# A change to a kernel

A Trainium2 kernel in raw Bass. Each change is traced through the code before it is run; then its result is given, and at the end why.

## The inputs

From the reference program:

~~~python
kernel_name = 'mk_conv_seq_d1_conv_nchw256_r2_e01132'
_drawn_inputs = setup_inputs
def setup_inputs(seed: int=0):
    np.random.seed(seed)
    _w = jnp.asarray
    def _rec_inputs():
        import jax
        import jax.numpy as jnp
        _gk = jax.random.key(seed)
        x = 7.22e-05 + 1 * jax.random.normal(jax.random.fold_in(_gk, 1), (8, 128, 32, 32), jnp.float32)
        return x
    x = _rec_inputs()
    def _L0_conv_setup():
        import jax, jax.numpy as jnp
        import numpy as np
        B, C, CI, H, W = (8, 128, 64, 32, 32)
        key = jax.random.key(seed)
        ks = jax.random.split(key, 8)
        s = 0.05
        return {'x': jax.random.normal(ks[0], (B, C, H, W), dtype=jnp.float32), 'Wq': jax.random.normal(ks[1], (CI, C), dtype=jnp.float32) * s, 'bq': jax.random.normal(ks[2], (CI,), dtype=jnp.float32) * s, 'Wk': jax.random.normal(ks[3], (CI, C), dtype=jnp.float32) * s, 'bk': jax.random.normal(ks[4], (CI,), dtype=jnp.float32) * s, 'Wv': jax.random.normal(ks[5], (C, C), dtype=jnp.float32) * s, 'bv': jax.random.normal(ks[6], (C,), dtype=jnp.float32) * s, 'gamma': jnp.zeros((1,), dtype=jnp.float32) + 0.5}
    _L0_conv_all = _L0_conv_setup()
    _L0_conv_in = {k: v for k, v in _L0_conv_all.items() if k in ('Wq', 'bq', 'Wk', 'bk', 'Wv', 'bv', 'gamma')}
    del _L0_conv_all
    return {'x': x, 'L0_conv_Wq': _L0_conv_in['Wq'], 'L0_conv_bq': _L0_conv_in['bq'], 'L0_conv_Wk': _L0_conv_in['Wk'], 'L0_conv_bk': _L0_conv_in['bk'], 'L0_conv_Wv': _L0_conv_in['Wv'], 'L0_conv_bv': _L0_conv_in['bv'], 'L0_conv_gamma': _L0_conv_in['gamma']}
def setup_inputs(seed=0):
    import zlib
    import numpy as np
    out = dict(_drawn_inputs(seed))
    spreads = {}
    factors = {'L0_conv_bq': 4.162, 'L0_conv_bk': 8.0}
    for name, (base, spread) in spreads.items():
        noise = np.random.default_rng([zlib.crc32(name.encode()), seed]).standard_normal(out[name].shape)
        drawn = base * np.exp(spread * noise) if base else spread * noise
        out[name] = jnp.asarray(drawn.astype(out[name].dtype))
    for name, factor in factors.items():
        out[name] = (out[name] * factor).astype(out[name].dtype)
    return out
~~~

## The kernel

This version passes the check below. Parts that the changes do not touch are left out, as marked.

~~~python
from contextlib import ExitStack
import concourse.bass as bass
import concourse.mybir as mybir
BATCHES = 8
CHANNELS = 128
HEAD = 64
PIXELS = 32 * 32
TILE = 128
CHUNK = 512
HALVES = PIXELS // CHUNK
TILES = PIXELS // TILE
CHUNK_TILES = CHUNK // TILE
HALF_TILES = CHUNK_TILES // 2
STEPS = HALVES * TILES
ALL_STEPS = BATCHES * STEPS
CHUNKS = BATCHES * HALVES
MAXES = 2 * CHUNK_TILES
VCOLS = 2 * CHANNELS + 2
AHEAD = 2
LAG = 2
RING = 8
# ... lines 22 to 31 stand in the diff
        return [(1, 2 * s), (1, 2 * s + 1)]
    if s < 12:
        return [(2, 2 * (s - 7)), (2, 2 * (s - 7) + 1)] if 7 <= s < 11 else []
    chunk = (s + 12) // TILES
    return [(chunk, (s + 12) % TILES)] if chunk < CHUNKS else []
# ... lines 37 to 55 stand in the diff
              for job in [("mx", c, i) for c, i in max_jobs(s)] + side_jobs(s)]
PLACE = {job: n for n, job in enumerate(WORK_ORDER)}
def bank_of(job):
    return PLACE[job] % 2
def job_before(job):
# ... lines 61 to 67 stand in the diff
    return MAXES * chunk + i + 1
def half_count(n, h):
    return HALVES * (n - 1) + h + 1
def loads(n, each=1):
    return 16 * each * ((n + 1) // 2 if n % 2 else n // 2)
def wait(engine, semaphore, count):
    if count > 0:
        engine.wait_ge(semaphore, count)
def attention_program(nc, x, Wq, bq, Wk, bk, Wv, bv, gamma, out):
# ... lines 77 to 84 left out
    with ExitStack() as ctx:
        def sbuf(name, shape, dtype):
            return ctx.enter_context(nc.sbuf_tensor(name, shape, dtype))
        def psum(name, shape, dtype):
            return ctx.enter_context(nc.psum_tensor(name, shape, dtype))
        def sem(name):
            return ctx.enter_context(nc.semaphore(name))
        identity = sbuf("identity", [128, 128], fp32)
        identity_r = sbuf("identity_r", [128, 128], fp32r)
# ... lines 94 to 101 stand in the diff
        b_qk = sbuf("b_qk", [2 * HEAD, 1], fp32)
        b_kk = sbuf("b_kk", [2 * HEAD, 1], fp32)
        b_qq = sbuf("b_qq", [2 * HEAD, 1], fp32)
        exp_of_identity = sbuf("exp_of_identity", [128, 1], fp32)
        b_v = sbuf("b_v", [CHANNELS, 1], fp32)
# ... lines 107 to 114 stand in the diff
        q_hihi = [sbuf(f"q_hihi{p}", [128, PIXELS], fp32r) for p in range(2)]
        k_hilo = [sbuf(f"k_hilo{p}", [128, PIXELS], fp32r) for p in range(2)]
        q_lomax = [sbuf(f"q_lomax{p}", [128, PIXELS], fp32r) for p in range(2)]
        k_hione = [sbuf(f"k_hione{p}", [128, PIXELS], fp32r) for p in range(2)]
        values = [sbuf(f"values{p}", [TILE, TILES, VCOLS], fp32r) for p in range(2)]
        values_b = [sbuf(f"values_b{p}", [TILE, TILES, CHANNELS + 2], bf16) for p in range(2)]
        neg_max = sbuf("neg_max", [TILE, 2, TILES], fp32)
        neg_max_r = sbuf("neg_max_r", [TILE, TILES], fp32r)
        weight = sbuf("weight", [TILE, RING, CHUNK], fp32)
        weight_hi = sbuf("weight_hi", [TILE, RING, CHUNK], fp32r)
        weight_lo = sbuf("weight_lo", [TILE, RING, CHUNK], bf16)
        low_sum = sbuf("low_sum", [TILE, CHUNK_TILES, CHANNELS + 1], fp32)
        total = sbuf("total", [TILE, CHUNK_TILES, CHANNELS + 1], fp32)
        one_over = sbuf("one_over", [TILE, CHUNK_TILES], fp32)
        scaled = sbuf("scaled", [TILE, CHUNK_TILES, CHANNELS], fp32)
        y_sb = sbuf("y_sb", [CHANNELS, HALVES, CHUNK], fp32)
        scores = psum("scores", [TILE, 2, CHUNK], fp32)
        sums = psum("sums", [TILE, CHUNK_TILES, CHUNK], fp32)
        work = psum("work", [128, 2 * CHUNK], fp32)
        w_qk_loaded = sem("w_qk_loaded")
        biases_loaded = sem("biases_loaded")
        rest_loaded = sem("rest_loaded")
        first_x_loaded = [sem(f"first_x_loaded{h}") for h in range(HALVES)]
        x_loaded = [sem(f"x_loaded{i}") for i in range(IMAGES)]
        spread_mx = [sem(f"spread_mx{p}") for p in range(2)]
        spread_rest = [sem(f"spread_rest{p}") for p in range(2)]
# ... lines 141 to 147 stand in the diff
        scaled_done = sem("scaled_done")
        w_turned = sem("w_turned")
        first_done = sem("first_done")
        qk_done = sem("qk_done")
        v_done = sem("v_done")
# ... lines 153 to 166 stand in the diff
        low_sum_done = sem("low_sum_done")
        max_rows_done = sem("max_rows_done")
        w_ready = sem("w_ready")
        b_ready = sem("b_ready")
        first_lo_done = sem("first_lo_done")
        qk_lo_done = sem("qk_lo_done")
        v_lo_done = sem("v_lo_done")
        neg_max_done = sem("neg_max_done")
        neg_max_r_done = sem("neg_max_r_done")
        weight_lo_done = sem("weight_lo_done")
        sums_freed = sem("sums_freed")
# ... lines 178 to 181 left out
        def bank(i):
            return work[:, i * CHUNK:(i + 1) * CHUNK]
        def chunk(h):
            return slice(h * CHUNK, (h + 1) * CHUNK)
        def tile(t):
            return slice(t * TILE, (t + 1) * TILE)
        def tiles_of_half(half):
            return range(half * HALF_TILES, (half + 1) * HALF_TILES)
        def tiles_slice(half):
            return slice(half * HALF_TILES, (half + 1) * HALF_TILES)
        def half_columns(half):
            return slice(half * HALF_TILES * TILE, (half + 1) * HALF_TILES * TILE)
        def quarter(half):
            return slice(half * CHUNK_TILES, (half + 1) * CHUNK_TILES)
        def image(n):
            return x_sb[:, n % IMAGES]
        def by_tiles(place):
            return place.rearrange("p (t c) -> p t c", c=CHANNELS)
        def wait_x(engine, n):
            if n > 0:
                engine.wait_ge(x_loaded[n % IMAGES], 16 * (n // IMAGES + (n % IMAGES > 0)))
            else:
                for h in range(HALVES):
# ... lines 205 to 215 stand in the diff
                sp.dma_start(image(n), x_dram[n]).then_inc(x_loaded[n % IMAGES], 16)
            def spread(n):
                p = n % 2
                sp.wait_ge(qk_hi_done, half_count(n, HALVES - 1))
                wait(sp, scores_done, STEPS * (n - 1))
                sp.dma_start(k_hilo[p][0:HEAD, :].bitcast(fp32), qk_hi[HEAD:2 * HEAD, :].bitcast(fp32)).then_inc(spread_mx[p], 16)
                sp.dma_start(q_hihi[p][0:HEAD, :].bitcast(fp32), qk_hi[0:HEAD, :].bitcast(fp32)).then_inc(spread_mx[p], 16)
                sp.dma_start(q_hihi[p][HEAD:2 * HEAD, :].bitcast(fp32), qk_hi[0:HEAD, :].bitcast(fp32)).then_inc(spread_mx[p], 16)
                sp.wait_ge(qk_lo_done, half_count(n, HALVES - 1))
                sp.dma_start(k_hilo[p][HEAD:2 * HEAD, :].bitcast(fp32), qk_lo[HEAD:2 * HEAD, :].bitcast(fp32)).then_inc(spread_mx[p], 16)
                sp.dma_start(q_lomax[p][0:HEAD, :].bitcast(fp32), qk_lo[0:HEAD, :].bitcast(fp32)).then_inc(spread_rest[p], 16)
                sp.dma_start(k_hione[p][0:HEAD, :].bitcast(fp32), qk_hi[HEAD:2 * HEAD, :].bitcast(fp32)).then_inc(spread_rest[p], 16)
            def store_y(c):
                sp.wait_ge(y_done, c + 1)
                sp.dma_start(out_dram[c // HALVES][:, chunk(c % HALVES)], y_sb[:, c % HALVES]).then_inc(y_stored[c % HALVES], 16)
            sp.dma_start(w_qk[HEAD:2 * HEAD, :], Wk).then_inc(w_qk_loaded, 16)
            sp.dma_start(x_sb[:, 0, chunk(0)], x_dram[0][:, chunk(0)]).then_inc(first_x_loaded[0], 16)
            for half in range(2):
                sp.dma_start(b_qq[half * HEAD:(half + 1) * HEAD, :],
                             bq.rearrange("(p a) -> p a", a=1)).then_inc(biases_loaded, 16)
            sp.dma_start(x_sb[:, 0, chunk(1)], x_dram[0][:, chunk(1)]).then_inc(first_x_loaded[1], 16)
            sp.dma_start(w_v[:, :], Wv).then_inc(rest_loaded, 16)
            sp.dma_start(b_v[:, :], bv.rearrange("(p a) -> p a", a=1)).then_inc(rest_loaded, 16)
            sp.dma_start(gamma_col[:, :], gamma.rearrange("(p a) -> p a", a=1).broadcast_to([128, 1])).then_inc(rest_loaded, 16)
# ... lines 240 to 242 left out
            for b in range(BATCHES):
# ... lines 244 to 247 left out
                if b + 2 < BATCHES:
                    spread(b + 2)
                store_y(2 * b)
            for half in range(2):
                cols = half_columns(half)
                sp.wait_ge(y_done, CHUNKS + half)
                sp.dma_start(out_dram[BATCHES - 1][:, chunk(1)][:, cols], y_sb[:, 1, cols]).then_inc(last_stored, 16)
            sp.wait_ge(y_stored[0], 16 * BATCHES)
            sp.wait_ge(y_stored[1], 16 * (BATCHES - 1))
            sp.wait_ge(last_stored, 16 * 2)
        @block.gpsimd
        def _(pool):
            pool.memset(identity[:, :], 0.0).then_inc(pool_setup, 1)
            pool.wait_ge(pool_setup, 1)
            pool.affine_select(out=identity[:, :], in_=identity[:, :], compare_op=ALU.not_equal, fill=1.0,
                               base=0, pattern=[[-1, 128]], channel_multiplier=1).then_inc(pool_setup, 1)
            pool.wait_ge(pool_setup, IDENTITY_MADE)
            pool.tensor_scalar(identity_r[:, :], identity[:, :], 0.0, 1.0, ALU.add, ALU.mult).then_inc(pool_setup, 1)
            pool.memset(low_sum[:, :, CHANNELS:CHANNELS + 1], 0.0).then_inc(pool_setup, 1)
            made = IDENTITY_MADE + 2
            for p in range(2):
                pool.wait_ge(pool_setup, made)
                pool.memset(values[p][:, :, 2 * CHANNELS:VCOLS].bitcast(fp32), 1.0).then_inc(pool_setup, 1)
                pool.memset(values_b[p][:, :, CHANNELS:CHANNELS + 2], 1.0).then_inc(pool_setup, 1)
                pool.wait_ge(pool_setup, made + 2)
                pool.memset(q_lomax[p][HEAD:128, :].bitcast(fp32), 0.0).then_inc(pool_setup, 1)
                pool.memset(k_hione[p][HEAD:128, :].bitcast(fp32), 0.0).then_inc(pool_setup, 1)
# ... lines 275 to 288 stand in the diff
                pool.tensor_tensor(values[0][:, quarter(half), 0:CHANNELS], v_first[:, half],
                                   values[0][:, quarter(half), CHANNELS:2 * CHANNELS], ALU.subtract).then_inc(first_v_lo_done, 1)
            def short_values(n, half):
                pool.wait_ge(v_hi_done, HALVES * n + half + 1)
                pool.tensor_scalar(values_b[n % 2][:, quarter(half), 0:CHANNELS],
                                   values[n % 2][:, quarter(half), CHANNELS:2 * CHANNELS].bitcast(fp32), 0.0, 1.0,
# ... lines 295 to 301 stand in the diff
                pool.wait_ge(one_over_done, c + 1)
# ... lines 303 to 317 stand in the diff
                    low_weights(s + 1)
                if k == 3 and b > 0:
# ... lines 320 to 329 stand in the diff
                name, n, i = job
                if name == "mx":
                    pe.wait_ge(neg_max_done, max_count(n, i))
                elif name == "qk":
                    pe.wait_ge(qk_lo_done, half_count(n, i))
                elif name == "v":
                    pe.wait_ge(v_lo_done, half_count(n, i))
                elif name == "mt":
                    pe.wait_ge(max_rows_done, n + 1)
                elif name == "out":
                    pe.wait_ge(y_done, n + 1)
# ... lines 341 to 355 stand in the diff
                                     start=True, stop=True)
                last.then_inc(v_done, 1)
            def max_scores(n, t, h, place):
                p = n % 2
                pe.matmul(place, q_hihi[p][:, tile(t)], k_hilo[p][:, chunk(h)], start=True, stop=True).then_inc(mx_done, 1)
            def turn_max(c, place):
                for t in range(CHUNK_TILES):
                    at = (c % HALVES) * CHUNK_TILES + t
                    last = pe.transpose(place[0:1, tile(t)].bitcast(fp32r), neg_max_r[:, at:at + 1], identity_r[:, :])
                last.then_inc(mt_done, 1)
            def turn_out(its, place):
                for it in its:
                    last = pe.transpose(place[:, tile(it)], scaled[:, it], identity[:, :])
                last.then_inc(out_turned, 1)
            def do_max(c, i):
                n, h = divmod(c, HALVES)
                if n > 0 and h == 0 and i == 0:
                    pe.wait_ge(spread_mx[n % 2], loads(n, SPREAD_MX))
                max_scores(n, h * CHUNK_TILES + i // 2, i % 2, take_bank(("mx", c, i)))
            def do_job(job):
                name, n, i = job
                place = take_bank(job)
                if name == "qk":
                    project_qk(n, i, place)
                elif name == "v":
                    wait_x(pe, n)
                    project_v(n, i, place)
                elif name == "mt":
                    pe.wait_ge(neg_max_r_done, n + 1)
                    turn_max(n, place)
                elif name == "out":
                    pe.wait_ge(scaled_done, n + 1)
                    turn_out(range(CHUNK_TILES), place)
            def score_tile(s):
                b, k = divmod(s, STEPS)
                h, j, p = k // TILES, k % TILES, b % 2
                if j == 0:
                    pe.wait_ge(max_rows_done, HALVES * b + h + 1)
                if k == 0 and b > 0:
                    pe.wait_ge(spread_rest[p], loads(b, SPREAD_REST))
                wait(pe, weight_hi_done, s - 1)
# ... lines 397 to 403 stand in the diff
                if h == 0 and j % CHUNK_TILES == 0:
                    half = j // CHUNK_TILES
                    if b == 0:
# ... lines 407 to 437 stand in the diff
            pe.wait_ge(pool_setup, IDENTITY_MADE)
            keep_busy(WARM_UP[0], sums[:, 0])
            pe.wait_ge(w_qk_loaded, 2 * 16)
            pe.transpose(bank(0)[:, 0:128], w_qk[:, :], identity[:, :]).then_inc(w_turned, 1)
            keep_busy(WARM_UP[1], sums[:, 0])
            def project_first(name):
                h = int(name[1])
                place = scores[:, h] if name[0] == "k" else bank(h)
                pe.wait_ge(first_x_loaded[h], 16)
                pe.matmul(place, (w_kk_t if name[0] == "k" else w_qq_t)[:, :].rearrange("c a m -> c (a m)"),
                          x_sb[:, 0, chunk(h)], start=True, stop=True).then_inc(first_done, 1)
# ... lines 449 to 473 stand in the diff
                score_tile(s)
            for s in range(ALL_STEPS + LAG):
                if s + AHEAD < ALL_STEPS:
                    score_tile(s + AHEAD)
                if s < ALL_STEPS:
# ... lines 479 to 485 stand in the diff
            for half in range(2):
                pe.wait_ge(last_scaled, half + 1)
                turn_out(tiles_of_half(half), scores[:, half])
        @block.scalar
        def _(act):
            act.dma_start(w_qk[0:HEAD, :], Wq).then_inc(w_qk_loaded, 16)
            for half in range(2):
                act.dma_start(b_kk[half * HEAD:(half + 1) * HEAD, :],
                              bk.rearrange("(p a) -> p a", a=1)).then_inc(biases_loaded, 16)
            act.wait_ge(pool_setup, IDENTITY_MADE)
            act.activation(exp_of_identity[:, :], identity[:, 0:1], ACT.Exp)
            def round_qk(n, h, place):
                act.wait_ge(qk_done, half_count(n, h))
                if h == 0 and n > 1:
# ... lines 500 to 510 stand in the diff
                               ACT.Copy).then_inc(v_hi_done, 1)
            def write_max_rows(c, place):
                n, h = divmod(c, HALVES)
                act.wait_ge(mt_done, c + 1)
                act.activation(q_lomax[n % 2][HEAD:HEAD + 1, chunk(h)], place[0:1, :], ACT.Copy).then_inc(max_rows_done, 1)
            def do_job(job):
                name, n, i = job
                if name == "qk":
                    round_qk(n, i, bank(bank_of(job)))
                elif name == "v":
                    round_v(n, i, bank(bank_of(job)))
                elif name == "mt":
                    write_max_rows(n, bank(bank_of(job)))
            def exponentials(s):
                r = s % RING
                act.wait_ge(scores_done, s + 1)
# ... lines 527 to 533 stand in the diff
                wait(act, sums_freed, 2 * (c - 1) + half + 1)
                act.activation(low_sum[:, tiles_slice(half), 0:CHANNELS], sums[:, tiles_slice(half), 0:CHANNELS],
                               ACT.Copy).then_inc(low_sum_done, 1)
            act.wait_ge(biases_loaded, 4 * 16)
            for i, name in enumerate(FIRST):
                h = int(name[1])
                act.wait_ge(first_done, i + 1)
                if name[0] == "k":
# ... lines 542 to 573 stand in the diff
        def _(dve):
            def rest_of_qk(n, h, place):
                dve.wait_ge(qk_hi_done, half_count(n, h))
                dve.scalar_tensor_tensor(qk_lo[:, chunk(h)], place, b_qk[:, :], qk_hi[:, chunk(h)],
                                         ALU.add, ALU.subtract).then_inc(qk_lo_done, 1)
            def rest_of_v(n, half, place):
                dve.wait_ge(v_hi_done, HALVES * n + half + 1)
                dve.tensor_tensor(values[n % 2][:, quarter(half), 0:CHANNELS], by_tiles(place),
                                  values[n % 2][:, quarter(half), CHANNELS:2 * CHANNELS], ALU.subtract).then_inc(v_lo_done, 1)
            def maximum(t, h, place):
                dve.reduce_max(neg_max[:, h, t:t + 1], place, AX.X, negate=True).then_inc(neg_max_done, 1)
            def round_max(c):
                cols = quarter(c % HALVES)
                dve.wait_ge(neg_max_done, MAXES * (c + 1))
                wait(dve, mt_done, c - 1)
                dve.tensor_tensor(neg_max_r[:, cols], neg_max[:, 0, cols], neg_max[:, 1, cols],
                                  ALU.min).then_inc(neg_max_r_done, 1)
            def finish(c, place):
                n, h = divmod(c, HALVES)
                dve.wait_ge(out_turned, c + 1)
                dve.wait_ge(pool_setup, SETUP_MADE)
                wait(dve, y_stored[h], 16 * n)
                dve.scalar_tensor_tensor(y_sb[:, h], place, gamma_bv[:, :], image(n)[:, chunk(h)],
                                         ALU.add, ALU.add).then_inc(y_done, 1)
            def do_max(c, i):
                n, h = divmod(c, HALVES)
                dve.wait_ge(mx_done, max_count(c, i))
                maximum(h * CHUNK_TILES + i // 2, i % 2, bank(bank_of(("mx", c, i))))
                if i == MAXES - 1:
                    round_max(c)
            def do_job(job):
                name, n, i = job
                if name == "qk":
                    rest_of_qk(n, i, bank(bank_of(job)))
                elif name == "v":
                    rest_of_v(n, i, bank(bank_of(job)))
                elif name == "out":
                    finish(n, bank(bank_of(job)))
# ... lines 612 to 618 stand in the diff
                dve.wait_ge(low_sum_done, 2 * c + half + 1)
                if half == 0:
                    wait(dve, scaled_done, c)
                dve.tensor_tensor(total[:, its], sums[:, its, CHANNELS:2 * CHANNELS + 1], low_sum[:, its],
                                  ALU.add).then_inc(sums_freed, 1)
            def invert(c, first, last):
                its = slice(first * HALF_TILES, (last + 1) * HALF_TILES)
                dve.wait_ge(sums_freed, 2 * c + last + 1)
                dve.reciprocal(one_over[:, its], total[:, its, CHANNELS]).then_inc(one_over_done, 1)
            def turned_twice(cols):
                return bank(0)[:, cols].rearrange("c (a m) -> c a m", a=1).broadcast_to([CHANNELS, 2, HEAD])
            dve.wait_ge(w_turned, 1)
            dve.tensor_copy(w_kk_t[:, :], turned_twice(slice(HEAD, 2 * HEAD))).then_inc(w_ready, 1)
            dve.tensor_copy(w_qq_t[:, :], turned_twice(slice(0, HEAD))).then_inc(w_ready, 1)
            dve.tensor_copy(w_qk_t[:, :], bank(0)[:, 0:2 * HEAD]).then_inc(w_ready, 1)
# ... lines 634 to 665 stand in the diff
                    for job in side_jobs(s - 1):
                        do_job(job)
                for c, i in max_jobs(s):
                    do_max(c, i)
                if s + 1 < ALL_STEPS and low_on_dve(s + 1):
                    low_weights(s + 1)
                if s >= LAG and (s - LAG) % TILES == TILES - 1:
                    c = (s - LAG) // TILES
# ... lines 674 to 679 left out
            for half in range(2):
# ... lines 681 to 683 left out
                for it in tiles_of_half(half):
                    done = dve.tensor_scalar(scaled[:, it], total[:, it, 0:CHANNELS], one_over[:, it:it + 1],
                                             1.0, ALU.mult, ALU.mult)
                done.then_inc(last_scaled, 1)
            n, h = divmod(c, HALVES)
            dve.wait_ge(y_stored[h], 16 * n)
            for half in range(2):
                dve.wait_ge(out_turned, c + half + 1)
                cols = half_columns(half)
                dve.scalar_tensor_tensor(y_sb[:, h, cols], scores[:, half, cols], gamma_bv[:, :],
                                         image(n)[:, chunk(h)][:, cols], ALU.add, ALU.add).then_inc(y_done, 1)
_INS = ["x", "L0_conv_Wq", "L0_conv_bq", "L0_conv_Wk", "L0_conv_bk", "L0_conv_Wv", "L0_conv_bv", "L0_conv_gamma"]
_OUT = (BATCHES, CHANNELS, 32, 32)
def kernel(**inputs):
# ... lines 698 to 702 left out
    for name in _INS:
        a = np.ascontiguousarray(inputs[name])
        arrays[f"in_{name}"] = a
        args.append(nc.dram_tensor(f"in_{name}", a.shape, mybir.dt.from_np(a.dtype), kind="ExternalInput").ap())
    args.append(nc.dram_tensor("out_0", _OUT, mybir.dt.float32, kind="ExternalOutput").ap())
# ... lines 708 to 710 left out
~~~

## The check

Each version is built for the chip and then run in the instruction-level simulator with its race detector on. The run must end, and the outputs must be finite and agree with the reference within bounds. A version can fail by a data race, a semaphore race, a deadlock, NaN or inf, wrong values, a read of memory that it has not written, or a refusal by the build. The simulator fills memory that was never written with NaN and refuses most reads of bytes that still belong to an earlier tile.

## Change 1, to the kernel above

~~~diff
--- before.py
+++ after.py
@@ -22,10 +22,12 @@
 IMAGES = 4
 IDENTITY_MADE = 2
 SETUP_MADE = 15
-WARM_UP = (14, 4)
+WARM_UP = (14, 4, 6)
 FIRST = ["k0", "q0", "k1", "q1"]
-FIRST_LO = ["k0", "k1", "q0", "q1"]
+FIRST_LO = ["k0", "k1"]
 DVE_LOW = (0, 4, 8, 13, 15)
+ALL_ON_POOL = 8
+BURST = 4
 SPREAD_MX, SPREAD_REST = 4, 2
 def max_jobs(s):
     if s < 4:
@@ -37,19 +39,19 @@
 def side_jobs(s):
     b, k = divmod(s, STEPS)
     jobs = []
-    if b == 0 and k in (0, 1):
-        jobs.append(("qk", 1, k))
+    if k == 1 and b > 0:
+        jobs.append(("v", b, 1))
     if k == 4:
         jobs.append(("mt", 2 * b + 1, 0))
-    if k == 5 and b > 0:
+    if k == 6 and b > 0:
         jobs.append(("out", 2 * b - 1, 0))
-    if k in (6, 9) and b + 1 < BATCHES:
-        jobs.append(("v", b + 1, (6, 9).index(k)))
-    if k in (10, 11) and b + 2 < BATCHES:
-        jobs.append(("qk", b + 2, k - 10))
+    if k in (7, 11) and b + 2 < BATCHES:
+        jobs.append(("qk", b + 2, (7, 11).index(k)))
+    if k == 9 and b + 1 < BATCHES:
+        jobs.append(("v", b + 1, 0))
     if k == 12 and b + 1 < BATCHES:
         jobs.append(("mt", 2 * b + 2, 0))
-    if k == 13:
+    if k == 14:
         jobs.append(("out", 2 * b, 0))
     return jobs
 WORK_ORDER = [job for s in range(ALL_STEPS)
@@ -61,7 +63,7 @@
     n = PLACE[job] - 2
     return WORK_ORDER[n] if n >= 0 else None
 def low_on_dve(s):
-    return s % STEPS in DVE_LOW
+    return s >= ALL_ON_POOL and s % STEPS in DVE_LOW
 def low_count(s):
     return sum(low_on_dve(i) == low_on_dve(s) for i in range(s + 1))
 def max_count(chunk, i):
@@ -94,8 +96,6 @@
         w_qk = sbuf("w_qk", [2 * HEAD, CHANNELS], fp32)
         w_v = sbuf("w_v", [CHANNELS, CHANNELS], fp32)
         w_qk_t = sbuf("w_qk_t", [CHANNELS, 2 * HEAD], fp32)
-        w_qk_hi = sbuf("w_qk_hi", [CHANNELS, 2 * HEAD], fp32r)
-        w_qk_lo = sbuf("w_qk_lo", [CHANNELS, 2 * HEAD], fp32r)
         w_v_t = sbuf("w_v_t", [CHANNELS, CHANNELS], fp32)
         w_kk_t = sbuf("w_kk_t", [CHANNELS, 2, HEAD], fp32)
         w_qq_t = sbuf("w_qq_t", [CHANNELS, 2, HEAD], fp32)
@@ -107,8 +107,7 @@
         gamma_col = sbuf("gamma_col", [128, 1], fp32)
         gamma_bv = sbuf("gamma_bv", [128, 1], fp32)
         x_sb = sbuf("x_sb", [CHANNELS, IMAGES, PIXELS], fp32)
-        x_hi = sbuf("x_hi", [CHANNELS, PIXELS], fp32r)
-        x_lo = sbuf("x_lo", [CHANNELS, PIXELS], fp32r)
+        q_first = sbuf("q_first", [HEAD, HALVES, CHUNK], fp32)
         v_first = sbuf("v_first", [TILE, HALVES, CHUNK_TILES, CHANNELS], fp32)
         qk_hi = sbuf("qk_hi", [2 * HEAD, PIXELS], fp32r)
         qk_lo = sbuf("qk_lo", [2 * HEAD, PIXELS], fp32r)
@@ -141,7 +140,7 @@
         last_stored = sem("last_stored")
         y_stored = [sem(f"y_stored{h}") for h in range(HALVES)]
         pool_setup = sem("pool_setup")
-        x_lo_done = sem("x_lo_done")
+        first_q_lo_done = sem("first_q_lo_done")
         first_v_lo_done = sem("first_v_lo_done")
         values_b_done = sem("values_b_done")
         weight_lo_pool_done = sem("weight_lo_pool_done")
@@ -153,14 +152,15 @@
         mx_done = sem("mx_done")
         mt_done = sem("mt_done")
         scores_done = sem("scores_done")
-        sums_step = sem("sums_step")
+        hi_step = sem("hi_step")
+        burst_done = sem("burst_done")
         sums_done = sem("sums_done")
         out_turned = sem("out_turned")
         first_hi_done = sem("first_hi_done")
         first_ones_done = sem("first_ones_done")
+        first_q_done = sem("first_q_done")
         first_v_done = sem("first_v_done")
         w_v_ready = sem("w_v_ready")
-        x_hi_done = sem("x_hi_done")
         qk_hi_done = sem("qk_hi_done")
         v_hi_done = sem("v_hi_done")
         weight_hi_done = sem("weight_hi_done")
@@ -205,11 +205,11 @@
                     engine.wait_ge(first_x_loaded[h], 16)
         def wait_low(engine, s):
             engine.wait_ge(weight_lo_done if low_on_dve(s) else weight_lo_pool_done, low_count(s))
-        def wait_summed(engine, s):
-            if s >= 0 and s % TILES == TILES - 1:
-                engine.wait_ge(sums_done, 2 * (s + 1) // TILES)
+        def wait_lo_summed(engine, s):
+            if s >= 0 and s % TILES >= TILES - BURST:
+                engine.wait_ge(sums_done, 2 * (s // TILES + 1))
             elif s >= 0:
-                engine.wait_ge(sums_step, s + 1 - (s + 1) // TILES)
+                engine.wait_ge(burst_done, s // TILES + 1)
         @block.sync
         def _(sp):
             def load_x(n):
@@ -275,14 +275,15 @@
                 pool.wait_ge(pool_setup, made + 4)
                 pool.memset(k_hione[p][HEAD:HEAD + 1, :].bitcast(fp32), 1.0).then_inc(pool_setup, 1)
                 made += 5
+            for h in range(HALVES):
+                pool.wait_ge(first_hi_done, FIRST.index(f"q{h}") + 1)
+                pool.wait_ge(first_q_done, h + 1)
+                pool.tensor_tensor(q_lomax[0][0:HEAD, chunk(h)], q_first[:, h], q_hihi[0][0:HEAD, chunk(h)],
+                                   ALU.subtract).then_inc(first_q_lo_done, 1)
             pool.wait_ge(pool_setup, made)
             pool.wait_ge(rest_loaded, 3 * 16)
             pool.tensor_scalar(gamma_bv[:, :], b_v[:, :], gamma_col[:, :], 1.0, ALU.mult, ALU.mult).then_inc(pool_setup, 1)
             pool.wait_ge(pool_setup, SETUP_MADE)
-            def rest_of_x(n, h):
-                pool.wait_ge(x_hi_done, half_count(n, h))
-                pool.tensor_tensor(x_lo[:, chunk(h)], image(n)[:, chunk(h)], x_hi[:, chunk(h)],
-                                   ALU.subtract).then_inc(x_lo_done, 1)
             def first_v_rest(half):
                 pool.wait_ge(first_v_done, half + 1)
                 pool.wait_ge(v_hi_done, half + 1)
@@ -295,7 +296,7 @@
                                    ALU.add, ALU.mult).then_inc(values_b_done, 1)
             def low_weights(s):
                 pool.wait_ge(weight_hi_done, s + 1)
-                wait_summed(pool, s - RING)
+                wait_lo_summed(pool, s - RING)
                 r = s % RING
                 pool.tensor_tensor(weight_lo[:, r], weight[:, r], weight_hi[:, r], ALU.subtract).then_inc(weight_lo_pool_done, 1)
             def scale(c):
@@ -303,15 +304,9 @@
                 wait(pool, out_turned, c)
                 by = one_over[:, :].rearrange("p (t a) -> p t a", a=1).broadcast_to([TILE, CHUNK_TILES, CHANNELS])
                 pool.tensor_tensor(scaled[:, :], total[:, :, 0:CHANNELS], by, ALU.mult).then_inc(scaled_done, 1)
-            pool.wait_ge(w_ready, 3)
-            pool.tensor_scalar(w_qk_hi[:, :], w_qk_t[:, :], 0.0, 1.0, ALU.add, ALU.mult).then_inc(pool_setup, 1)
-            pool.wait_ge(pool_setup, SETUP_MADE + 1)
-            pool.tensor_tensor(w_qk_lo[:, :], w_qk_t[:, :], w_qk_hi[:, :], ALU.subtract).then_inc(pool_setup, 1)
             for half in range(HALVES):
                 first_v_rest(half)
                 short_values(0, half)
-            for h in range(HALVES):
-                rest_of_x(1, h)
             for s in range(ALL_STEPS):
                 b, k = divmod(s, STEPS)
                 if s + 1 < ALL_STEPS and not low_on_dve(s + 1):
@@ -320,10 +315,10 @@
                     scale(2 * b - 1)
                 if k == 11:
                     scale(2 * b)
-                if k in (7, 10) and b + 1 < BATCHES:
-                    short_values(b + 1, (7, 10).index(k))
-                if k in (8, 9) and b + 2 < BATCHES:
-                    rest_of_x(b + 2, k - 8)
+                if k == 2 and b > 0:
+                    short_values(b, 1)
+                if k == 10 and b + 1 < BATCHES:
+                    short_values(b + 1, 0)
         @block.tensor
         def _(pe):
             def wait_read_out(job):
@@ -341,15 +336,13 @@
             def take_bank(job):
                 held = job_before(job)
                 if held is None:
-                    pe.wait_ge(first_lo_done, FIRST_LO.index(f"q{bank_of(job)}") + 1)
+                    pe.wait_ge(first_q_done, bank_of(job) + 1)
                 else:
                     wait_read_out(held)
                 return bank(bank_of(job))
             def project_qk(n, h, place):
-                pe.wait_ge(x_lo_done, half_count(n, h))
-                pe.matmul(place, w_qk_hi[:, :], x_hi[:, chunk(h)], start=True, stop=False)
-                pe.matmul(place, w_qk_lo[:, :], x_hi[:, chunk(h)], start=False, stop=False)
-                pe.matmul(place, w_qk_hi[:, :], x_lo[:, chunk(h)], start=False, stop=True).then_inc(qk_done, 1)
+                wait_x(pe, n)
+                pe.matmul(place, w_qk_t[:, :], image(n)[:, chunk(h)], start=True, stop=True).then_inc(qk_done, 1)
             def project_v(n, half, place):
                 for t in range(CHUNK_TILES):
                     last = pe.matmul(place[:, tile(t)], image(n)[:, tile(half * CHUNK_TILES + t)], w_v_t[:, :],
@@ -397,7 +390,7 @@
                 pe.matmul(scores[:, s % 2], k_hilo[p][:, tile(j)], q_hihi[p][:, chunk(h)], start=True, stop=False)
                 pe.matmul(scores[:, s % 2], k_hione[p][:, tile(j)], q_lomax[p][:, chunk(h)],
                           start=False, stop=True).then_inc(scores_done, 1)
-            def weighted_sums(s):
+            def sums_hi(s):
                 b, k = divmod(s, STEPS)
                 h, j, p, r = k // TILES, k % TILES, b % 2, s % RING
                 c = HALVES * b + h
@@ -407,31 +400,33 @@
                         pe.wait_ge(first_v_lo_done, half + 1)
                     else:
                         pe.wait_ge(v_lo_done, half_count(b, half))
-                    pe.wait_ge(values_b_done, HALVES * b + half + 1)
                 pe.wait_ge(weight_hi_done, s + 1)
-                def hi(it):
-                    pe.matmul(sums[:, it, 0:VCOLS], weight_hi[:, r, tile(it)], values[p][:, j],
-                              start=(j == 0), stop=False)
-                def lo(it):
-                    return pe.matmul(sums[:, it, CHANNELS:VCOLS], weight_lo[:, r, tile(it)],
+                for it in range(CHUNK_TILES):
+                    if j == 0 and it % HALF_TILES == 0:
+                        wait(pe, sums_freed, 2 * (c - 1) + it // HALF_TILES + 1)
+                    last = pe.matmul(sums[:, it, 0:VCOLS], weight_hi[:, r, tile(it)], values[p][:, j],
+                                     start=(j == 0), stop=False)
+                last.then_inc(hi_step, 1)
+            def sums_lo(s):
+                b, k = divmod(s, STEPS)
+                h, p = k // TILES, b % 2
+                steps = range(s - BURST + 1, s + 1)
+                if h == 0:
+                    pe.wait_ge(values_b_done, HALVES * b + (k % TILES) // CHUNK_TILES + 1)
+                for i in steps:
+                    wait_low(pe, i)
+                def lo(it, i):
+                    j = i % TILES
+                    return pe.matmul(sums[:, it, CHANNELS:VCOLS], weight_lo[:, i % RING, tile(it)],
                                      values_b[p][:, j], start=False, stop=(j == TILES - 1))
-                if j < TILES - 1:
-                    for it in range(CHUNK_TILES):
-                        if j == 0 and it % HALF_TILES == 0:
-                            wait(pe, sums_freed, 2 * (c - 1) + it // HALF_TILES + 1)
-                        hi(it)
-                    wait_low(pe, s)
-                    for it in range(CHUNK_TILES):
-                        last = lo(it)
-                    last.then_inc(sums_step, 1)
-                else:
-                    wait_low(pe, s)
-                    for half in range(2):
-                        for it in tiles_of_half(half):
-                            hi(it)
-                        for it in tiles_of_half(half):
-                            last = lo(it)
+                for half in range(2):
+                    for it in tiles_of_half(half):
+                        for i in steps:
+                            last = lo(it, i)
+                    if s % TILES == TILES - 1:
                         last.then_inc(sums_done, 1)
+                    elif half == 1:
+                        last.then_inc(burst_done, 1)
             def keep_busy(turns, place):
                 for _ in range(turns):
                     pe.transpose(place[:, 0:128], identity[:, :], identity[:, :])
@@ -449,25 +444,29 @@
             for name in FIRST[:3]:
                 pe.wait_ge(w_ready, 1 if name[0] == "k" else 3)
                 project_first(name)
-            pe.wait_ge(rest_loaded, 3 * 16)
-            pe.transpose(bank(1)[:, 0:128], w_v[:, :], identity[:, :]).then_inc(w_turned, 1)
             pe.wait_ge(first_hi_done, FIRST.index("q0") + 1)
             pe.wait_ge(first_lo_done, FIRST_LO.index("k0") + 1)
             for t in range(CHUNK_TILES):
                 max_scores(0, t, 0, sums[:, t])
-            pe.wait_ge(w_v_ready, 1)
             project_first(FIRST[3])
             pe.wait_ge(first_ones_done, HALVES)
+            pe.wait_ge(rest_loaded, 3 * 16)
+            pe.transpose(scores[:, 0, 0:128], w_v[:, :], identity[:, :]).then_inc(w_turned, 1)
             pe.wait_ge(first_lo_done, FIRST_LO.index("k1") + 1)
-            for half in range(HALVES):
-                for t in tiles_of_half(half):
-                    pe.wait_ge(neg_max_done, t + 1)
-                    max_scores(0, t, 1, sums[:, t])
-                project_v(0, half, scores[:, half])
+            for t in range(CHUNK_TILES):
+                pe.wait_ge(neg_max_done, t + 1)
+                max_scores(0, t, 1, sums[:, t])
+                if t % HALF_TILES == HALF_TILES - 1:
+                    pe.wait_ge(w_v_ready, 1)
+                    project_v(0, t // HALF_TILES, scores[:, t // HALF_TILES])
+            for h in range(HALVES):
+                pe.wait_ge(neg_max_done, CHUNK_TILES + h + 1)
+                project_qk(1, h, sums[:, h])
             pe.wait_ge(neg_max_r_done, 1)
             pe.wait_ge(pool_setup, SETUP_MADE)
-            turn_max(0, sums[:, 0])
-            pe.wait_ge(first_lo_done, FIRST_LO.index("q0") + 1)
+            turn_max(0, sums[:, 2])
+            keep_busy(WARM_UP[2], sums[:, 3])
+            pe.wait_ge(first_q_lo_done, HALVES)
             pe.wait_ge(first_hi_done, len(FIRST))
             for s in range(AHEAD):
                 pe.wait_ge(first_v_done, s + 1)
@@ -479,7 +478,12 @@
                     for c, i in max_jobs(s):
                         do_max(c, i)
                 if s >= LAG:
-                    weighted_sums(s - LAG)
+                    if s == LAG:
+                        pe.wait_ge(qk_lo_done, HALVES)
+                        pe.wait_ge(max_rows_done, 1)
+                    sums_hi(s - LAG)
+                    if (s - LAG) % BURST == BURST - 1:
+                        sums_lo(s - LAG)
                 if s < ALL_STEPS:
                     for job in side_jobs(s):
                         do_job(job)
@@ -500,11 +504,6 @@
                     act.wait_ge(spread_rest[(n - 1) % 2], loads(n - 1, SPREAD_REST))
                     act.wait_ge(spread_mx[(n - 1) % 2], loads(n - 1, SPREAD_MX))
                 act.activation(qk_hi[:, chunk(h)], place, ACT.Identity, bias=b_qk[:, :]).then_inc(qk_hi_done, 1)
-            def round_x(n, h):
-                wait_x(act, n)
-                if n > 1:
-                    act.wait_ge(qk_done, half_count(n - 1, h))
-                act.activation(x_hi[:, chunk(h)], image(n)[:, chunk(h)], ACT.Copy).then_inc(x_hi_done, 1)
             def round_v(n, half, place):
                 act.wait_ge(v_done, HALVES * n + half + 1)
                 act.activation(values[n % 2][:, quarter(half), CHANNELS:2 * CHANNELS], by_tiles(place),
@@ -527,7 +526,7 @@
                 if s >= RING:
                     wait_low(act, s - RING)
                 act.activation(weight[:, r], scores[:, s % 2], ACT.Exp)
-                wait_summed(act, s - RING)
+                wait(act, hi_step, s - RING + 1)
                 act.activation(weight_hi[:, r], scores[:, s % 2], ACT.Exp).then_inc(weight_hi_done, 1)
             def take_low_sum(c, half):
                 act.wait_ge(sums_done, 2 * c + half + 1)
@@ -542,32 +541,30 @@
                     act.activation(k_hilo[0][:, chunk(h)], scores[:, h], ACT.Identity, bias=b_kk[:, :]).then_inc(first_hi_done, 1)
                 else:
                     act.activation(q_hihi[0][:, chunk(h)], bank(h), ACT.Identity, bias=b_qq[:, :]).then_inc(first_hi_done, 1)
+                    act.activation(q_first[:, h], bank(h)[0:HEAD, :], ACT.Identity, bias=b_qq[0:HEAD, :]).then_inc(first_q_done, 1)
                 if name == "k1":
-                    act.wait_ge(w_turned, 2)
-                    act.activation(w_v_t[:, :], bank(1)[:, 0:128], ACT.Copy, scale=gamma_col[:, :]).then_inc(w_v_ready, 1)
+                    act.wait_ge(pool_setup, SETUP_MADE - 1)
                     for i in range(HALVES):
                         act.activation(k_hione[0][0:HEAD, chunk(i)], scores[0:HEAD, i], ACT.Identity,
                                        bias=b_kk[0:HEAD, :]).then_inc(first_ones_done, 1)
+            act.wait_ge(w_turned, 2)
+            act.activation(w_v_t[:, :], scores[:, 0, 0:128], ACT.Copy, scale=gamma_col[:, :]).then_inc(w_v_ready, 1)
             for half in range(HALVES):
                 round_v(0, half, scores[:, half])
                 act.activation(v_first[:, half], by_tiles(scores[:, half]), ACT.Copy).then_inc(first_v_done, 1)
-            for h in range(HALVES):
-                round_x(1, h)
             act.wait_ge(pool_setup, SETUP_MADE)
-            write_max_rows(0, sums[:, 0])
+            write_max_rows(0, sums[:, 2])
             for s in range(AHEAD):
+                round_qk(1, s, sums[:, s])
                 exponentials(s)
             for s in range(ALL_STEPS):
-                b, k = divmod(s, STEPS)
                 if s + AHEAD < ALL_STEPS:
                     exponentials(s + AHEAD)
-                for job in side_jobs(s):
-                    do_job(job)
                 if s >= LAG and (s - LAG) % TILES == TILES - 1:
                     for half in range(2):
                         take_low_sum((s - LAG) // TILES, half)
-                if k in (7, 8) and b + 2 < BATCHES:
-                    round_x(b + 2, k - 7)
+                for job in side_jobs(s):
+                    do_job(job)
             for half in range(2):
                 take_low_sum(CHUNKS - 1, half)
         @block.vector
@@ -612,7 +609,7 @@
             def low_weights(s):
                 r = s % RING
                 dve.wait_ge(weight_hi_done, s + 1)
-                wait_summed(dve, s - RING)
+                wait_lo_summed(dve, s - RING)
                 dve.tensor_tensor(weight_lo[:, r], weight[:, r], weight_hi[:, r], ALU.subtract).then_inc(weight_lo_done, 1)
             def add_half(c, half):
                 its = tiles_slice(half)
@@ -634,32 +631,25 @@
             dve.wait_ge(biases_loaded, 4 * 16)
             dve.tensor_copy(b_qk[0:HEAD, :], b_qq[0:HEAD, :]).then_inc(b_ready, 1)
             dve.tensor_copy(b_qk[HEAD:2 * HEAD, :], b_kk[HEAD:2 * HEAD, :]).then_inc(b_ready, 1)
-            def first_lo(name):
-                h = int(name[1])
-                dve.wait_ge(first_hi_done, FIRST.index(name) + 1)
-                if name[0] == "k":
-                    low = slice(HEAD, 2 * HEAD)
-                    done = dve.scalar_tensor_tensor(k_hilo[0][low, chunk(h)], scores[low, h], b_kk[low, :],
-                                                    k_hilo[0][low, chunk(h)], ALU.add, ALU.subtract)
-                else:
-                    done = dve.scalar_tensor_tensor(q_lomax[0][0:HEAD, chunk(h)], bank(h)[0:HEAD, :], b_qq[0:HEAD, :],
-                                                    q_hihi[0][0:HEAD, chunk(h)], ALU.add, ALU.subtract)
-                done.then_inc(first_lo_done, 1)
+            def first_lo(h):
+                dve.wait_ge(first_hi_done, FIRST.index(f"k{h}") + 1)
+                low = slice(HEAD, 2 * HEAD)
+                dve.scalar_tensor_tensor(k_hilo[0][low, chunk(h)], scores[low, h], b_kk[low, :],
+                                         k_hilo[0][low, chunk(h)], ALU.add, ALU.subtract).then_inc(first_lo_done, 1)
             def first_maximum(t, h):
                 dve.wait_ge(mx_done, h * CHUNK_TILES + t + 1)
                 maximum(t, h, sums[:, t])
-            first_lo("k0")
+            first_lo(0)
             first_maximum(0, 0)
             first_maximum(1, 0)
-            first_lo("k1")
+            first_lo(1)
             first_maximum(2, 0)
             first_maximum(3, 0)
             for t in range(CHUNK_TILES):
                 first_maximum(t, 1)
             round_max(0)
-            first_lo("q0")
-            first_lo("q1")
-            low_weights(0)
+            for h in range(HALVES):
+                rest_of_qk(1, h, sums[:, h])
             for s in range(ALL_STEPS):
                 b, k = divmod(s, STEPS)
                 if s > 0:
~~~

### Trace

1. The diff, hunk by hunk.
   - Constants: `WARM_UP` gains a third entry, `FIRST_LO` shrinks to the k halves, and `ALL_ON_POOL = 8` and `BURST = 4` are added.
   - `side_jobs`: v half 1 moves to k=1 of its own batch, out to k=6 and 14, qk to k=7 and 11, v half 0 to k=9. Batch 1's qk leaves the list.
   - `low_on_dve(s)` now also requires `s >= ALL_ON_POOL`.
   - Buffers: `w_qk_hi/lo` and `x_hi/lo` go; `q_first` comes.
   - Semaphores: `hi_step`, `burst_done`, `first_q_done` and `first_q_lo_done` come; `sums_step`, `x_hi_done` and `x_lo_done` go.
   - `wait_summed` becomes `wait_lo_summed`.
   - Pool: subtracts q's low part, drops the w_qk split and `rest_of_x`, and moves `short_values`.
   - PE: `project_qk` is one fp32 matmul, `weighted_sums` splits into `sums_hi` and `sums_lo`, and the start-up is reordered.
   - ACT: writes `q_first`, turns w_v out of scores bank 0, handles `round_qk(1, s)` at the start, and puts side jobs last.
   - DVE: `first_lo` covers k only, `rest_of_qk(1, h)` is added, and `low_weights(0)` is removed.

2. Setup counts. Pool increments `pool_setup` to 4 before the p loop, then 5 per p: 9, 14. `gamma_bv` makes 15. ACT waits for `SETUP_MADE - 1` = 14 inside "k1". Pool reaches 14 before it waits for `first_q_done`, so there is no cycle. The q1 part on Pool waits for `first_hi_done` 4, which ACT gives after k1. This agrees.

3. Is w_v's transpose into `scores[:, 0, 0:128]` clear of readers? PE has waited for `first_lo_done` 1 (DVE's read of bank 0) and `first_ones_done` 2 (ACT's last reads). ACT's copy to `w_v_t` follows `w_turned` 2, and `project_v(0, 0, scores[:, 0])` follows `w_v_ready`. Scores bank 1 is released by `first_lo_done` 2 and the ones. No collision.

4. Sums banks at start-up. `project_qk(1, h, sums[:, h])` waits for `neg_max_done` 5+h, which is DVE's second-half maximum of tile h. `turn_max` into `sums[:, 2]` follows `neg_max_r_done`, itself after `neg_max_done` 8. `w_qk_t` was covered by `w_ready` 3 for q0. ACT reads `sums[:, h]`, and DVE reads it after `qk_hi_done` h+1. The first `sums_hi` waits for `qk_lo_done` 2 and `max_rows_done` 1. The banks are free. `b_qk` has no direct wait on ACT, but `qk_done` depends on later DVE results from its strict FIFO.

5. Work banks. Places 0 and 1 wait for `first_q_done` 1 and 2. ACT increments after `q_first`, its last read of `bank(h)`, and DVE no longer reads those banks for q. Good.

6. Moved v jobs. For b=1, v half 0 runs at s=9 and half 1 at s=17. The `sums_hi` for k=20-16=4 comes in PE's turn 22 and waits for `v_lo_done` half_count(1,1) = 2. `values_b_done` for b=1 is 3 at k=3 and 4 at k=7; Pool supplies them at s=10 and s=18. The old contents of `values[1]` belong to b-2 and were read by matmuls ahead of these on PE. The counts match.

7. Burst counters. Steps 0..3 finish with `burst_done` 1; steps 4..7 with `sums_done` 2. `wait_lo_summed(0)` asks `burst_done >= 1`, and `wait_lo_summed(4)` asks `sums_done >= 2`. `hi_step` gains one per step, and ACT asks s-7, that is, step s-8 done. Right for both rings. In PSUM, the j=0 hi matmul with start=True covers columns 0:258, and the later lo matmuls into 128:258 only accumulate, so the written bits hold.

8. Who makes `weight_lo` for each step? Before the change, step 0 was in `DVE_LOW` and DVE called `low_weights(0)` ahead of its loop. Now `low_on_dve(0)` is `0 >= 8 and ...`, False, so step 0 belongs to Pool. Pool's loop reads `if s + 1 < ALL_STEPS and not low_on_dve(s + 1): low_weights(s + 1)`, whose first call is for step 1. Is there a call for 0 ahead of that loop? The printed lines there are `first_v_rest(half)`, `short_values(0, half)`, then `for s in range(ALL_STEPS):`. None. On DVE the call is deleted, and its loop also starts at s+1 and only for its own steps. So `weight_lo[:, 0]` gets no write for step 0.

9. Does the missing increment hold PE back before the read? PE reaches `sums_lo(3)` in turn s=5, with steps 0..3. `wait_low(pe, i)` asks `weight_lo_pool_done` 1, 2, 3, 4. Pool's increments are step 1→1, 2→2, 3→3, 4→4. Step 4 needs `weight_hi_done` 5: `score_tile(4)` is issued in PE's turn 2, ahead of this, and ACT's exponentials(4) needs nothing from the burst. Pool's `wait_lo_summed(-4)` does nothing. The wait for 4 is therefore met one step late, by step 4.

10. The read. `lo(0, 0)` uses `weight_lo[:, 0 % RING, tile(0)]`, slot 0. The next writer of slot 0 is step 8, on DVE (`8 in DVE_LOW`, 8 >= 8), and it waits `wait_lo_summed(dve, 0)`, `burst_done >= 1`, which comes only after `sums_lo(3)`. So on every schedule slot 0 is unwritten when PE reads it. No memset touches `weight_lo`. The simulator's fill there is NaN.

11. Later consequence. Pool's total stays one below `low_count` of its last step. `sums_lo(7)` asks 8 and gets it from step 9; `sums_lo(11)` asks 11 and gets it from step 12. In the final bursts no later Pool step exists, so PE would wait for ever on step 126 (k=14). That hang lies at the very end, far behind the burst of steps 0..3.

12. Remaining places. `q_first` is SBUF, so Pool's `tensor_tensor` over partitions 0:64 is legal. ACT's reuse of `weight[:, r]` waits on a count that is only late, never early. The left-out load lines for x cannot be checked, but the finding does not rest on them.

13. Weighing. Start-up, banks and burst counters hold. The certain and earliest fault is the orphaned `low_weights(0)`: the first low burst should read slot 0 of `weight_lo`, memory never written. If the simulator reported this only by value, it would appear as NaN; a hang at the end ranks last. Forecast: failure by a read of unwritten memory.

Verdict before the run: it reads memory that it has not written, or goes out of bounds (chance of passing: 3 in 100).

### Result

The version read memory that it had not written, or went out of bounds.

~~~text
RuntimeError: Attempt to read data for sbuf tensor weight_lo (id: 42) accessed memory that's uninitialized
~~~

## Trying a fix

Step 8 found it: the `weight_lo` of the message is the buffer whose slot 0 nobody fills for step 0, since `low_on_dve(0)` is now False and Pool's loop begins at `low_weights(1)`. Pool must make step 0 itself, ahead of that loop, which also corrects its total.

~~~diff
--- before.py
+++ after.py
@@ -308,4 +308,5 @@
                 first_v_rest(half)
                 short_values(0, half)
+            low_weights(0)
             for s in range(ALL_STEPS):
                 b, k = divmod(s, STEPS)
~~~

Pool now writes slot 0 and its increments equal `low_count`, so `wait_low` counts true steps and the last bursts can finish. The new wait for `weight_hi_done` 1 stands after `first_v_rest` and `short_values`, and ACT's `exponentials(0)` needs only earlier Pool work, so no cycle appears. What remains is a second fault hidden behind the first burst, such as a race between the moved jobs; the recounted waits make that unlikely. Chance of passing: 88 in 100.

The patched version passed the check.

The pass confirms that the one missing call was the fault the check met, and no second fault shows in the simulator; the patched version was not run on a chip. It cures: step 0 gets its writer and Pool's count is whole. Pool's only added wait is the one that this work needs. No part of the change is given up, and no other printed place lacks such a call.

## Why change 1 failed

The rule is in the code: a step's owner must make one call per step, because the semaphore counts calls and does not name slots. In the kernel before the change, 0 stood in `DVE_LOW` without a lower bound, and DVE's own call ahead of its loop wrote the slot.

A chip would be harmed: stale bytes enter the first sums, and PE would hang in `sums_lo(127)` (not run).

The trace in hindsight. Step 8 decided it by looking for a call for step 0 on both engines; steps 9 and 10 carried it to the read. Recounted, `low_count(11)` is 11, and without the call for step 0 Pool reaches 11 only with step 12, as step 11 has it. Step 11 is wrong to speak of final bursts in the plural: `sums_lo(123)` would still be served by step 124, which is Pool's, and only `sums_lo(127)` has no later Pool step. That hang was not reached by the failing run; the patched version does not have it, since the added call restores the missing increment. Step 12 left the unprinted x loads open.

To carry over. When a predicate that assigns steps to engines changes, list for each engine which steps its calls really cover, the one before the loop included; a count-only semaphore can be satisfied by later steps and hide the missing one.
